# A change to a kernel

A Trainium2 kernel in raw Bass. Each change is traced through the code before it is run; then its result is given, and at the end why.

## The inputs

The reference program's inputs, by name, type and shape:

~~~text
L0_attn_x: float32 [8, 512, 256]
L0_attn_norm_w: float32 [256]
L0_attn_norm_b: float32 [256]
L0_attn_in_w: float32 [256, 1024]
L0_attn_in_b: float32 [1024]
L0_attn_conv_w: float32 [512, 4]
L0_attn_conv_b: float32 [512]
L0_attn_bc_w: float32 [512, 32]
L0_attn_bc_b: float32 [32]
L0_attn_dtr_w: float32 [512, 16]
L0_attn_dtr_b: float32 [16]
L0_attn_dt_w: float32 [16, 512]
L0_attn_dt_b: float32 [512]
L0_attn_out_w: float32 [512, 256]
L0_attn_out_b: float32 [256]
L0_ffn_wqkv: float32 [2, 256, 1536]
L0_ffn_q_scale: float32 [2, 64]
L0_ffn_k_scale: float32 [2, 64]
L0_ffn_wo: float32 [2, 512, 256]
L0_ffn_ln_g: float32 [2, 256]
L0_ffn_ln_b: float32 [2, 256]
L0_ffn_w1: float32 [2, 256, 1364]
L0_ffn_b1: float32 [2, 1364]
L0_ffn_w2: float32 [2, 682, 256]
L0_ffn_b2: float32 [2, 256]
L1_attn_Wq: float32 [256, 1024]
L1_attn_Wk: float32 [256, 1024]
L1_attn_Wv: float32 [256, 1024]
L1_attn_Wf: float32 [256, 1024]
L1_attn_Wb: float32 [256, 16]
L1_attn_A_log: float32 [16]
L1_attn_dt_bias: float32 [1024]
L1_attn_Wg: float32 [256, 1024]
L1_attn_bg: float32 [1024]
L1_attn_Wo: float32 [1024, 256]
L1_attn_norm_w: float32 [64]
L1_ffn_W1: float32 [1024, 256]
L1_ffn_W2: float32 [256, 1024]
L1_ffn_ln_g: float32 [256]
L1_ffn_ln_b: float32 [256]
L1_ffn_router_W: float32 [128, 256]
L1_ffn_router_b: float32 [128]
L1_ffn_raw_U: float32 [128, 256]
L1_ffn_raw_V: float32 [128, 256]
L1_ffn_gamma: float32 [1, 1, 256]
~~~

## The kernel

This version passes the check below. Parts that the changes do not touch are left out, as marked.

~~~python
from contextlib import ExitStack
import numpy as np
import concourse.bass as bass
from concourse import mybir
F32 = mybir.dt.float32
ACT = mybir.ActivationFunctionType
ALU = mybir.AluOpType
AX = mybir.AxisListType.X
P = 128
B, L, H = 8, 512, 256
NT = L // P
HC = H // P
LN_EPS = 1e-5
INNER, NS, CONV, DTR = 512, 16, 4, 16
IC = INNER // P
DEPTH, NH, DH, WIN = 2, 8, 64, 128
FI = NH * DH
FC = FI // P
HID = int(H * 4 * 2 / 3)
UC = -(-HID // P)
LAST = HID - (UC - 1) * P
QK_SCALE = 8.0
LH, LD = 16, 64
KD = LH * LD
KC = KD // P
NB, FF, TOPK, TAU, UNIT_EPS = 128, 1024, 8, 10.0, 1e-6
FFC = FF // P
# ... lines 28 to 44 left out
    after = (i[None, :] > i[:, None]).astype(np.float32)
# ... lines 46 to 51 left out
CONST_AT = {}
# ... lines 53 to 58 left out
    def __init__(self, products, banks, filled, emptied):
        self.banks, self.filled_sem, self.emptied_sem = banks, filled, emptied
        self.place, self.by, self.nth, count = {}, [], [], {}
        for i, (key, engine) in enumerate(products):
            assert key not in self.place, key
            self.place[key] = i
            count[engine] = count.get(engine, 0) + 1
            self.by.append(engine)
            self.nth.append(count[engine])
    def bank(self, key):
        return self.banks[self.place[key] % len(self.banks)]
    def claim(self, pe, key):
        before = self.place[key] - len(self.banks)
        if before >= 0:
            pe.wait_ge(self.emptied_sem[self.by[before]], self.nth[before])
        return self.bank(key)
    def filled(self, eng, key):
        eng.wait_ge(self.filled_sem, self.place[key] + 1)
        return self.bank(key)
    def emptied(self, eng, key):
        i = self.place[key]
        eng.wait_ge(self.emptied_sem[self.by[i]], self.nth[i])
class Chain:
    def __init__(self, eng, sem):
        self.eng, self.sem, self.count = eng, sem, 0
    def __call__(self, instruction):
        self.count += 1
        instruction.then_inc(self.sem, 1)
        self.eng.wait_ge(self.sem, self.count)
def split3(ap, n):
    return ap.rearrange("p (a b) -> p a b", a=n)
def spread(column, shape):
    return column.unsqueeze(2).to_broadcast(shape)
def end_of_turn(eng, arrived, go):
    eng.drain().then_inc(arrived, 1)
    eng.wait_ge(go, 1)
    eng.sem_clear(go)
ATT = [(l, t) for l in range(DEPTH) for t in range(NT)]
PAIRS = FC
STEPS = [(n, c) for n in range(NS) for c in range(IC)]
SEGMENTS = {}
# ... lines 100 to 105 left out
def chunks(segment, place, places=4):
    first, n = SEGMENTS.get(segment, (0, 0))
    per = -(-n // places)
    skip = places - -(-n // per) if n else places
    if place < skip:
        return range(0)
    at = (place - skip) * per
    return range(first + at, first + min(n, at + per))
def segment_rows(segment):
    first, n = SEGMENTS.get(segment, (0, 0))
    return range(first * 2 // IC, (first + n) * 2 // IC)
def score_heads(p):
    return [4 * (p // 2) + 2 * i + p % 2 for i in range(2)]
def block_products():
    out = []
    for l in range(DEPTH):
        out += [(("hT", l, c), "act") for c in range(HC)]
        for t in range(NT):
            out += [(("q", l, t), "dve"), (("k", l, t), "dve"), (("v", l, t), "act"),
                    (("qT", l, t), "act"), (("kT", l, t), "act")]
            out += [(("s", l, t, p), "dve") for p in range(PAIRS)]
            out += [(("pT", l, t, p), "act") for p in range(PAIRS)]
            out += [(("o", l, t), "dve"), (("oT", l, t), "act"), (("wo", l, t), "dve")]
        out += [(("nT", l, c), "act") for c in range(HC)]
        for f in range(UC):
            out += [(("gate", l, f), "act"), (("up", l, f), "dve")]
        out += [(("down", l, t), "dve") for t in range(NT)]
    return out
def ssm_products():
    out = [(("zT", c), "act") for c in range(HC)]
    out += [(("xb", f), "act") for f in range(IC)]
    out += [(("B",), "act"), (("C",), "act"), (("R",), "act")]
    out += [(("dt", c), "dve") for c in range(IC)] + [(("mean",), "dve")]
    for n in range(NS):
        out += [(("Brow", n), "act"), (("Crow", n), "dve")]
    out += [(("z", f), "act") for f in range(IC)] + [(("ssm", t), "dve") for t in range(NT)]
    return out
def stage_one(nc, w, mid, consts):
    with ExitStack() as ctx:
        def sb(name, shape, dt=F32):
            return ctx.enter_context(nc.sbuf_tensor("one_" + name, shape, dt))
        turn_sems = []
        def sem(name, per_turn=True):
            s = ctx.enter_context(nc.semaphore("one_" + name))
            if per_turn:
                turn_sems.append(s)
            return s
        ps = ctx.enter_context(nc.psum_tensor("one_ps", [P, 8, 512], F32))
        ident = sb("ident", [P, P])[:]
# ... lines 155 to 161 left out
        ones = sb("ones", [1, P])
# ... lines 163 to 167 left out
        cols, at = {}, 0
# ... lines 169 to 193 left out
        scratch = sb("scratch", [P, 2, L])
# ... lines 195 to 203 left out
        nmax = sb("nmax", [P, 2, 2])
        rsum = sb("rsum", [P, 2, NH])
        rinv = sb("rinv", [P, NH])
        zT = sb("zT", [P, HC, L])
        xb = sb("xb", [P, IC, L + CONV - 1])
        y = sb("y", [P, IC, L])
        xa = sb("xa", [P, IC, L])
        dt = sb("dt", [P, IC, L])
        bcr = sb("bcr", [NS, 3, L])
        brow = sb("brow", [P, 2, L])
        decay = sb("decay", [P, 4, L])
        st = sb("st", [P, 4, L])
        wload = sem("wload", False)
        setup = sem("setup", False)
        arrived = sem("arrived")
        go = {e: sem("go_" + e, False) for e in ("pe", "act", "dve", "pool")}
        FB = Banks(block_products(), [ps[:, i, :] for i in range(4)], sem("blk_filled"),
                   {"act": sem("blk_act_emptied"), "dve": sem("blk_dve_emptied")})
        MB = Banks(ssm_products(), [ps[:, 4 + i, :] for i in range(4)], sem("ssm_filled"),
                   {"act": sem("ssm_act_emptied"), "dve": sem("ssm_dve_emptied")})
        x_loaded = sem("x_loaded")
        stored = sem("stored")
        shifted = sem("shifted")
        x_again = sem("x_again")
# ... lines 228 to 238 left out
        p_ready = sem("p_ready")
        n_ready = sem("n_ready")
        out_ready = sem("out_ready")
        conv_ready = sem("conv_ready")
        xa_ready = sem("xa_ready")
        pre_ready = sem("pre_ready")
        e_ready = sem("e_ready")
        sp_ready = sem("sp_ready")
        dt_ready = sem("dt_ready")
        decay_ready = sem("decay_ready")
        bx_ready = sem("bx_ready")
        scanned = sem("scanned")
        hc_ready = sem("hc_ready")
        y_added = sem("y_added")
        zs_ready = sem("zs_ready")
        gated_ready = sem("gated_ready")
        def const(name):
            a, n = CONST_AT[name]
            return consts[:, a:a + n]
        weight_loads = [
            (ident, const("ident")), (window[:], const("window")), (rope_table, const("rope")), (in_w[:], w["L0_attn_in_w"].rearrange("(c p) n -> p c n", p=P)),
            (out_w[:], w["L0_attn_out_w"].rearrange("(c p) n -> p c n", p=P)),
            (bc_w[:], w["L0_attn_bc_w"].rearrange("(c p) n -> p c n", p=P)),
# ... lines 262 to 318 left out
        def _(pe):
            def mm(out, lhsT, rhs, first, last):
                return pe.matmul(out, lhsT, rhs, start=first, stop=last)
            def close(product, banks):
                product.then_inc(banks.filled_sem, 1)
            def turn(banks, key, source, n):
                bank = banks.claim(pe, key)
                for i in range(n):
                    last = pe.transpose(bank[:, i * P:(i + 1) * P], source(i), ident)
                close(last, banks)
            def ssm_inputs():
                pe.wait_ge(zn_ready, NT)
                for c in range(HC):
                    turn(MB, ("zT", c), lambda t: xs[:, t, c * P:(c + 1) * P], NT)
                ssm_project("xb", 0)
            def ssm_project(name, first_chunk):
                MB.emptied(pe, ("zT", HC - 1))
                for f in range(IC):
                    bank = MB.claim(pe, (name, f))
                    at = (first_chunk + f) * P
                    for c in range(HC):
                        last = mm(bank, in_w[:, c, at:at + P], zT[:, c, :], c == 0, c == HC - 1)
                    close(last, MB)
            def ssm_rates():
# ... lines 343 to 349 left out
                for c in range(IC):
                    bank = MB.claim(pe, ("dt", c))
                    close(mm(bank, dt_w[:, c * P:(c + 1) * P], bcr[:, 2, :], True, True), MB)
                bank = MB.claim(pe, ("mean",))
                pe.wait_ge(dt_ready, IC)
                for c in range(IC):
                    last = mm(bank[0:NS, :], mean_w[:], dt[:, c, :], c == 0, c == IC - 1)
                close(last, MB)
            def ssm_row(n):
                if n == 0:
                    MB.emptied(pe, ("mean",))
                pick = ident[0:NS, n:n + 1].to_broadcast([NS, P])
                for i, name in enumerate(("Brow", "Crow")):
                    bank = MB.claim(pe, (name, n))
                    close(mm(bank, pick, bcr[:, i, :], True, True), MB)
            def features(l):
                if l == 0:
                    pe.wait_ge(xn_ready, NT)
                else:
                    FB.emptied(pe, ("down", l - 1, NT - 1))
                for c in range(HC):
                    turn(FB, ("hT", l, c), lambda t: xf[:, t, c * P:(c + 1) * P], NT)
            def project(l, t):
                FB.emptied(pe, ("hT", l, HC - 1))
                for i, name in enumerate("qkv"):
                    bank = FB.claim(pe, (name, l, t))
                    for c in range(HC):
                        last = mm(bank, hT[:, c, t * P:(t + 1) * P], wqkv[:, l, c, i * FI:(i + 1) * FI],
                                  c == 0, c == HC - 1)
                    close(last, FB)
            def turn_qk(l, t):
                g = l * NT + t
                for i, name in enumerate(("qT", "kT")):
                    pe.wait_ge(qk_ready, 2 * g + i + 1)
                    turn(FB, (name, l, t), lambda p: qk[:, i, p * P:(p + 1) * P], PAIRS)
            def scores(l, t):
                g = l * NT + t
                FB.emptied(pe, ("kT", l, t))
                for p in range(PAIRS):
                    bank = split3(FB.claim(pe, ("s", l, t, p)), 2)
                    for h, head in enumerate(score_heads(p)):
                        rows = slice(head % 2 * DH, (head % 2 + 1) * DH)
                        for k in range(0 if t else 1, 2):
                            last = mm(bank[:, h, k * P:(k + 1) * P], qT[rows, head // 2, :],
                                      kT[rows, (g + k - 1) % 2, head // 2, :], True, True)
                    close(last, FB)
            def turn_p(l, t):
                g = l * NT + t
                for p in range(PAIRS):
                    bank = FB.claim(pe, ("pT", l, t, p)).rearrange("p (h k q) -> p h k q", h=2, k=2)
                    pe.wait_ge(p_ready, g * PAIRS + p + 1)
                    for h in range(2):
                        for k in range(0 if t else 1, 2):
                            last = pe.transpose(bank[:, h, k, :], sm[:, p % 2, h, k * P:(k + 1) * P], ident)
                    close(last, FB)
            def attend(l, t):
                g = l * NT + t
                bank = FB.claim(pe, ("o", l, t))
                FB.emptied(pe, ("pT", l, t, PAIRS - 1))
                for h in range(NH):
                    for k in range(0 if t else 1, 2):
                        last = mm(bank[:, h * DH:(h + 1) * DH], pT[:, h, k, :],
                                  vv[:, (g + k - 1) % 2, h * DH:(h + 1) * DH], k == 0 or t == 0, k == 1)
                close(last, FB)
            def attend_out(l, t):
                FB.emptied(pe, ("o", l, t))
                turn(FB, ("oT", l, t), lambda c: orow[:, c * P:(c + 1) * P], FC)
                bank = FB.claim(pe, ("wo", l, t))
                FB.emptied(pe, ("oT", l, t))
                for c in range(FC):
                    last = mm(bank[:, 0:H], oT[:, c, :], wo[:, l, c, :], c == 0, c == FC - 1)
                close(last, FB)
            def ffn_in(l):
                pe.wait_ge(n_ready, (l + 1) * NT)
                for c in range(HC):
                    turn(FB, ("nT", l, c), lambda t: xs[:, t, c * P:(c + 1) * P], NT)
            def ffn_hidden(l, f):
                if f == 0:
                    FB.emptied(pe, ("nT", l, HC - 1))
                m = P if f < UC - 1 else LAST
                for name, at in (("gate", HID), ("up", 0)):
                    bank = FB.claim(pe, (name, l, f))
                    for c in range(HC):
                        last = mm(bank[0:m, :], w1[:, l, c, at + f * P:at + f * P + m], hT[:, c, c:c + L],
                                  c == 0, c == HC - 1)
                    close(last, FB)
            def ffn_down(l):
                FB.emptied(pe, ("up", l, UC - 1))
                for t in range(NT):
                    bank = FB.claim(pe, ("down", l, t))
                    for f in range(UC):
                        m = P if f < UC - 1 else LAST + 1
                        last = mm(bank[:, 0:H], u[0:m, f, t * P:(t + 1) * P], w2[0:m, l, f, :],
                                  f == 0, f == UC - 1)
                    close(last, FB)
            def ssm_out():
                pe.wait_ge(gated_ready, IC)
                for t in range(NT):
                    bank = MB.claim(pe, ("ssm", t))[:, 0:H]
                    for c in range(IC):
                        mm(bank, y[:, c, t * P:(t + 1) * P], out_w[:, c, :], c == 0, False)
                    close(mm(bank, ones[:], out_b[:], False, True), MB)
# ... lines 452 to 485 left out
        def _(act):
            def run(out, src, func, **kw):
                return nc.scalar.activation(out, src, func, **kw)
            def ssm_prepare():
# ... lines 490 to 501 left out
                for c in range(IC):
                    MB.emptied(act, ("dt", c))
                    run(dt[:, c, :], dt[:, c, :], ACT.Exp).then_inc(e_ready, 1)
                for c in range(IC):
                    act.wait_ge(e_ready, c + 1)
                    run(dt[:, c, :], dt[:, c, :], ACT.Ln, bias=one[:]).then_inc(sp_ready, 1)
            def take_rows(segment):
                for n in segment_rows(segment):
                    src = MB.filled(act, ("Brow", n))
                    if n >= 2:
                        act.wait_ge(bx_ready, IC * (n - 1))
                    run(brow[:, n % 2, :], src, ACT.Copy).then_inc(MB.emptied_sem["act"], 1)
            def decays(chunk_range):
                for j in chunk_range:
                    for i in (2 * j, 2 * j + 1):
                        n, c = STEPS[i]
                        if i == 0:
                            act.wait_ge(dt_ready, IC)
                        if i >= 4:
                            act.wait_ge(scanned, i - 3)
                        run(decay[:, i % 4, :], dt[:, c, :], ACT.Exp, scale=-(n + 1.0)).then_inc(decay_ready, 1)
            def features(l):
                for c in range(HC):
                    run(hT[:, c, c:c + L], FB.filled(act, ("hT", l, c)), ACT.Copy)\
                        .then_inc(FB.emptied_sem["act"], 1)
            def squares(l, t):
                g = l * NT + t
                for i, name in enumerate("qk"):
                    bank = FB.filled(act, (name, l, t))
                    if 2 * g + i >= 1:
                        act.wait_ge(ssq_ready, 2 * g + i)
                    run(sq, bank, ACT.Square).then_inc(sq_ready, 1)
                bank = FB.filled(act, ("v", l, t))
                run(vv[:, g % 2, :], bank, ACT.Copy).then_inc(FB.emptied_sem["act"], 1)
# ... lines 536 to 541 left out
                def exps(p):
                    act.wait_ge(smax_ready, g * PAIRS + p + 1)
                    for h, head in enumerate(score_heads(p)):
                        s = sm[:, p % 2, h, lo:2 * P]
                        last = run(s, s, ACT.Exp, bias=nmax[:, p % 2, h:h + 1],
                                   accum_out=rsum[:, g % 2, head:head + 1])
                    last.then_inc(p_ready, 1)
                def take(p):
                    src = FB.filled(act, ("pT", l, t, p)).rearrange("p (h k q) -> p h k q", h=2, k=2)
                    k = 0 if t else 1
                    first, last = score_heads(p)
                    run(pT[:, first:last + 1:2, k:2, :], src[:, :, k:2, :], ACT.Copy)\
                        .then_inc(FB.emptied_sem["act"], 1)
# ... lines 555 to 611 left out
        def _(dve):
            chain = Chain(dve, dve_chain)
            norms = [0]
            def tt(out, a, b, op):
                return nc.vector.tensor_tensor(out, a, b, op)
            def norm(src, dst, signal):
# ... lines 618 to 622 left out
                chain(last)
                nc.vector.tensor_scalar(var[:], mv[:, :, 1], LN_EPS, None, ALU.add).then_inc(var_ready, 1)
                norms[0] += 1
                dve.wait_ge(rstd_ready, norms[0])
                for t in range(NT):
                    nc.vector.tensor_scalar(dst[:, t, :], src[:, t, :], mv[:, t, 0:1], rstd[:, t:t + 1],
                                            ALU.subtract, ALU.mult).then_inc(signal, 1)
            def ssm_prepare():
                for k in range(CONV):
# ... lines 632 to 642 left out
                for c in range(IC):
                    nc.vector.tensor_scalar(dt[:, c, :], MB.filled(dve, ("dt", c)), cols["dt_b"][:, c:c + 1],
                                            20.0, ALU.add, ALU.min).then_inc(MB.emptied_sem["dve"], 1)
                for c in range(IC):
                    dve.wait_ge(sp_ready, c + 1)
                    nc.vector.tensor_scalar(dt[:, c, :], dt[:, c, :], 0.001, 0.1, ALU.max, ALU.min)\
                        .then_inc(dt_ready, 1)
                MB.emptied(dve, ("B",))
                tt(bcr[:, 0, :], bcr[:, 0, :], MB.filled(dve, ("mean",))[0:NS, :], ALU.mult)\
                    .then_inc(MB.emptied_sem["dve"], 1)
            def scans(chunk_range):
                for j in chunk_range:
                    pair = (2 * j, 2 * j + 1)
                    for i in pair:
                        dve.wait_ge(decay_ready, i + 1)
                        dve.wait_ge(bx_ready, i + 1)
                        s = st[:, i % 4, :]
                        nc.vector.tensor_tensor_scan(s, decay[:, i % 4, :], s, 0.0, ALU.mult, ALU.add)\
                            .then_inc(scanned, 1)
                    for i in pair:
                        n, c = STEPS[i]
                        crow = MB.filled(dve, ("Crow", n))
                        dve.wait_ge(scanned, i + 1)
                        dst = y[:, c, :] if n == 0 else st[:, i % 4, :]
                        ins = tt(dst, st[:, i % 4, :], crow, ALU.mult)
                        ins.then_inc(MB.emptied_sem["dve"] if c == IC - 1 else hc_ready, 1)
            def rotate(l, t):
                g = l * NT + t
# ... lines 671 to 687 left out
                for i in range(2):
                    rows = qk[:, i, :].rearrange("p (h d) -> p h d", h=NH)
                    dve.wait_ge(rnorm_ready, 2 * g + i + 1)
                    tt(rows, rows, spread(rnorm[:, i, :], [P, NH, DH]), ALU.mult).then_inc(qk_ready, 1)
            def attention(l, t):
                g = l * NT + t
                lo = 0 if t else P
                scans(chunks((l, t), 0))
                for p in range(PAIRS):
# ... lines 697 to 702 left out
                    tt(s, bank[:, :, lo:2 * P], window[:, lo:2 * P].unsqueeze(1)
                       .to_broadcast([P, 2, 2 * P - lo]), ALU.add).then_inc(FB.emptied_sem["dve"], 1)
                    FB.emptied(dve, ("s", l, t, p))
                    nc.vector.tensor_reduce(nmax[:, p % 2, :], s, AX, ALU.max, negate=True).then_inc(smax_ready, 1)
                    if p % 2:
                        scans(chunks((l, t), 1 + p // 2))
# ... lines 709 to 717 left out
            def add_rows(key, t):
                tt(xf[:, t, :], xf[:, t, :], FB.filled(dve, key)[:, 0:H], ALU.add)\
                    .then_inc(FB.emptied_sem["dve"], 1)
            def ffn(l):
# ... lines 722 to 724 left out
                for f in range(UC):
# ... lines 726 to 729 left out
                    nc.vector.scalar_tensor_tensor(
                        out=u[0:m, f, :], in0=bank[0:m, :], scalar=cols["b1"][0:m, at:at + 1],
                        in1=gl[0:m, f % 2, :], op0=ALU.add, op1=ALU.mult).then_inc(FB.emptied_sem["dve"], 1)
                    if f == 2:
                        scans(chunks((l, "ffn"), 1, 2))
                for t in range(NT):
                    add_rows(("down", l, t), t)
            dve.memset(xb[:], 0.0)
            dve.memset(hT[:], 0.0)
            dve.memset(hid[32:64, (UC - 1) * L:UC * L], 1.0)
            dve.memset(zeros[:], 0.0)
            dve.memset(ones[:], 1.0)
            dve.memset(one[:], 1.0)
            dve.memset(neghalf[:], -0.5)
            dve.memset(mean_w[:], 1.0 / INNER)
            dve.wait_ge(wload, 16 * len(weight_loads))
            table = rope_table.rearrange("p (k t d) -> p k t d", k=4, t=NT)
            for l in range(DEPTH):
                for i in range(2):
                    s = scales[:, i, l, :]
                    flip = split3(s, 2)[:, ::-1, :]
                    tt(rope[:, l, 2 * i], table[:, 2 * i], s.unsqueeze(1).to_broadcast([P, NT, DH]), ALU.mult)
                    for t in range(NT):
                        ins = tt(split3(rope[:, l, 2 * i + 1, t], 2), split3(table[:, 2 * i + 1, t], 2), flip,
                                 ALU.mult)
            ins.then_inc(setup, 1)
# ... lines 756 to 783 left out
        def _(pool):
            norms, tiles = [0], [0]
            def inverse_roots():
                norms[0] += 1
                pool.wait_ge(var_ready, norms[0])
                nc.gpsimd.tensor_tensor(rstd[:], var[:], neghalf[:, 0:NT], ALU.pow).then_inc(rstd_ready, 1)
            def inverse_norms(g):
                for i in range(2):
                    pool.wait_ge(ssq_ready, 2 * g + i + 1)
                    nc.gpsimd.tensor_scalar(ssq[:, i, :], ssq[:, i, :], 1e-24, None, ALU.max)\
                        .then_inc(pool_chain, 1)
                    pool.wait_ge(pool_chain, 2 * g + i + 1)
                    nc.gpsimd.tensor_tensor(rnorm[:, i, :], ssq[:, i, :], neghalf[:], ALU.pow)\
                        .then_inc(rnorm_ready, 1)
            def inputs(j):
                for i in (2 * j, 2 * j + 1):
                    n, c = STEPS[i]
                    MB.emptied(pool, ("Brow", n))
                    if i >= 4 + IC:
                        pool.wait_ge(y_added, i - 4 - IC + 1)
                    nc.gpsimd.tensor_tensor(st[:, i % 4, :], brow[:, n % 2, :], xa[:, c, :], ALU.mult)\
                        .then_inc(bx_ready, 1)
            def product_ready(i):
                n, c = STEPS[i]
                if c == IC - 1:
                    MB.emptied(pool, ("Crow", n))
                else:
                    pool.wait_ge(hc_ready, n * (IC - 1) + c + 1)
            def sums(j):
                for i in (2 * j, 2 * j + 1):
                    n, c = STEPS[i]
                    product_ready(i)
                    if n == 0:
                        continue
                    if n >= 2:
                        pool.wait_ge(y_added, i - 2 * IC + 1)
                    nc.gpsimd.tensor_tensor(y[:, c, :], y[:, c, :], st[:, i % 4, :], ALU.add).then_inc(y_added, 1)
            def segment(key, between=None, halfway=None):
                first, n = SEGMENTS.get(key, (0, 0))
                if n:
                    inputs(first)
                if between:
                    between()
                for j in range(first, first + n):
                    if j + 1 < first + n:
                        inputs(j + 1)
                    sums(j)
                    if halfway and j == first + n // 2 - 1:
                        halfway()
            pool.wait_ge(setup, 1)
            with pool.Fori(0, B):
# ... lines 835 to 841 left out
                segment("tail")
                pool.wait_ge(y_added, (NS - 1) * IC)
                for f in range(IC):
                    MB.emptied(pool, ("z", f))
# ... lines 846 to 848 left out
QUAD = 4
HALF = KD // 2
def score_quad(j):
    return [2 * (QUAD * (j // 2) + i) + j % 2 for i in range(QUAD)]
def mixer_products():
    out = [(("xT", c), "act") for c in range(HC)] + [(("nT", c), "act") for c in range(HC)]
    out += [(("r",), "dve")] + [(("q", f), "act") for f in range(KC)]
    out += [(("beta",), "act"), (("hl",), "dve"), (("nq",), "dve")]
    out += [(("h", f), "act") for f in range(FFC)] + [(("hzT",), "act")]
    def keys_values(t):
        return [((name, t, i), "act") for name in "kv" for i in range(2)]
    def finish(t):
        return [(("oT", t, i), "act") for i in range(2)] + [(("y", t), "dve")]
    out += keys_values(0)
    for t in range(NT):
        out += [(("kT", t, i), "act") for i in range(2)]
        out += [(("s", t, j), "dve") for j in range(LH // QUAD)]
        out += finish(t - 1) if t else []
        out += [((name, t, i), "act") for name in "fg" for i in range(2)]
        out += keys_values(t + 1) if t + 1 < NT else []
        out += [(("o", t, i), "dve") for i in range(2)]
        out += [(("u", t, i), "dve") for i in range(2)] if t + 1 < NT else []
    return out + finish(NT - 1)
def stage_two(nc, w, mid, result, consts):
    with ExitStack() as ctx:
        def sb(name, shape, dt=F32):
            return ctx.enter_context(nc.sbuf_tensor("two_" + name, shape, dt))
        turn_sems = []
        def sem(name, per_turn=True):
            s = ctx.enter_context(nc.semaphore("two_" + name))
            if per_turn:
                turn_sems.append(s)
            return s
        ps = ctx.enter_context(nc.psum_tensor("two_ps", [P, 8, 512], F32))
        first = CONST_AT["after"][0]
        cst = sb("cst", [P, _at - first])
        ident_sb = sb("ident", [P, P])
        def const(name):
            a, n = CONST_AT[name]
            return cst[:, a - first:a - first + n]
        ident = ident_sb[:]
        wk, wv, wf, wg, wq = [sb("w" + n, [P, HC, KD]) for n in "kvfgq"]
        wb = sb("wb", [P, HC, LH])
        wo = sb("wo", [P, KC, H])
        w1t = sb("w1t", [P, HC, FF])
        w2t = sb("w2t", [P, FFC, H])
        router = sb("router", [P, HC, NB])
        ubasis = sb("ubasis", [P, H])
        uT = sb("uT", [P, HC, NB])
        vbasis = sb("vbasis", [P, H])
        gamma = sb("gamma", [P, H])
        rows = sb("rows", [1, 2 * KD + NB])
        ones = sb("ones", [1, P])
        one = sb("one", [P, 1])
        neghalf = sb("neghalf", [P, NT * LH])
        col = sb("col", [P, 2 * HC + 1])
        rate = sb("rate", [P, LH + LH // 2])
        decay_s = sb("decay_s", [P, LH, P])
        decay_q = sb("decay_q", [P, LH // 2, P])
        decay_k = sb("decay_k", [P, LH])
        decay_all = sb("decay_all", [P, LH // 2])
        unit = sb("unit", [P, 4])
        xi = sb("xi", [P, NT, H])
        xn = sb("xn", [P, NT, H])
        zn = sb("zn", [P, NT, H])
        xT = sb("xT", [P, HC, L])
        squares = xn[:, 0, :]
        nT = sb("nT", [P, HC, L])
        qT = sb("qT", [P, KC, L])
        big = sb("big", [P, KC, L])
        beta = sb("beta", [P, NT, LH])
        qnorm = sb("qnorm", [P, NT, LH])
        r = sb("r", [P, NT, NB])
        rest = zn[:, :, 0:NB]
        alpha = zn[:, :, NB:2 * NB]
        top = sb("top", [P, NT, TOPK])
        mass = sb("mass", [P, 4, NT])
        hzT = nT[:, 0, :]
        k = sb("k", [P, 2, KD])
        v = sb("v", [P, 2, KD])
        vt = sb("vt", [P, KD])
        sqs = sb("sqs", [P, KD])
        kn = sb("kn", [P, LH])
        on = sb("on", [P, LH])
# ... lines 933 to 935 left out
        g = sb("g", [P, KD])
        gate = sb("gate", [P, KD])
        state = sb("state", [P, LH // 2, LD])
        o = sb("o", [P, KD])
        oT = sb("oT", [P, KC, P])
        stat = sb("stat", [P, NT, 6])
        mv = sb("mv", [P, NT, 2])
        var = sb("var", [P, NT])
        rstd = sb("rstd", [P, NT])
        wload = sem("wload", False)
        memset_done = sem("memset_done", False)
        prep = {e: sem("prep_" + e, False) for e in ("act", "dve", "pool", "pe")}
        arrived = sem("arrived")
        go = {e: sem("go_" + e, False) for e in ("pe", "act", "dve", "pool")}
        BK = Banks(mixer_products(), [ps[:, i, :] for i in range(8)], sem("filled"),
                   {"act": sem("act_emptied"), "dve": sem("dve_emptied")})
        x_loaded = sem("x_loaded")
        stored = sem("stored")
        dve_chain = sem("dve_chain")
        pool_chain = sem("pool_chain")
        var_ready = sem("var_ready")
        rstd_ready = sem("rstd_ready")
# ... lines 958 to 979 left out
        def wide(name):
            return w[name].rearrange("(c p) n -> p c n", p=P)
# ... lines 982 to 998 left out
        LOADED = 16 * len(weight_loads)
# ... lines 1000 to 1019 left out
        def _(pe):
            def mm(out, lhsT, rhs, first, last):
                return pe.matmul(out, lhsT, rhs, start=first, stop=last)
            def close(product):
                product.then_inc(BK.filled_sem, 1)
            def turn(key, source, n):
                bank = BK.claim(pe, key)
                for i in range(n):
                    last = pe.transpose(bank[:, i * P:(i + 1) * P], source(i), ident)
                close(last)
            def columns(name, weights, src, n):
                for f in range(n):
                    bank = BK.claim(pe, (name, f))
                    for c in range(HC):
                        last = mm(bank, weights[:, c, f * P:(f + 1) * P], src[:, c, :], c == 0, c == HC - 1)
                    close(last)
            def token_rows(key, t, weights, bias=None):
                bank = BK.claim(pe, key)
                for c in range(HC):
                    last = mm(bank, xT[:, c, t * P:(t + 1) * P], weights[:, c, :], c == 0,
                              c == HC - 1 and bias is None)
                if bias is not None:
                    last = mm(bank, ones[:], bias, False, True)
                close(last)
            def routing():
                BK.emptied(pe, ("nT", HC - 1))
                bank = BK.claim(pe, ("r",))
                for t in range(NT):
                    at = slice(t * P, (t + 1) * P)
                    for c in range(HC):
                        mm(bank[:, at], nT[:, c, at], router[:, c, :], c == 0, False)
                    last = mm(bank[:, at], ones[:], rows[:, 2 * KD:], False, True)
                close(last)
            def small_products():
                bank = BK.claim(pe, ("beta",))
                for t in range(NT):
                    for c in range(HC):
                        last = mm(bank[:, t * LH:(t + 1) * LH], xT[:, c, t * P:(t + 1) * P], wb[:, c, :],
                                  c == 0, c == HC - 1)
                close(last)
                bank = BK.claim(pe, ("hl",))
                for t in range(NT):
                    at = slice(t * P, (t + 1) * P)
                    for c in range(HC):
                        last = mm(bank[:, at], xT[:, c, at], uT[:, c, :], c == 0, c == HC - 1)
                close(last)
                bank = BK.claim(pe, ("nq",))
                pe.wait_ge(qsq_ready, KC)
                for t in range(NT):
                    for j in range(KC):
                        at = t * LH + 2 * j
                        last = mm(bank[:, at:at + 2], big[:, j, t * P:(t + 1) * P], const("heads"), True, True)
                close(last)
            def keys_values(t):
                for name, weights in (("k", wk), ("v", wv)):
                    for i in range(2):
                        token_rows((name, t, i), t, weights[:, :, i * HALF:(i + 1) * HALF])
            def finish(t):
                pe.wait_ge(o_ready, t + 1)
                for i in range(2):
                    turn(("oT", t, i), lambda c: o[:, (4 * i + c) * P:(4 * i + c + 1) * P], 4)
                bank = BK.claim(pe, ("y", t))[:, 0:H]
                at = slice(t * P, (t + 1) * P)
                BK.emptied(pe, ("oT", t, 1))
                for f in range(FFC):
                    mm(bank, big[:, f, at], w2t[:, f, :], f == 0, False)
                for c in range(KC):
                    mm(bank, oT[:, c, :], wo[:, c, :], False, False)
                close(mm(bank, hzT[:, at], vbasis[:], False, True))
# ... lines 1089 to 1094 left out
            with pe.Fori(0, B):
# ... lines 1096 to 1110 left out
                for t in range(NT):
# ... lines 1112 to 1114 left out
                        turn(("kT", t, i), lambda c: k[:, t % 2, (4 * i + c) * P:(4 * i + c + 1) * P], 4)
                    BK.emptied(pe, ("kT", t, 1))
                    for j in range(LH // QUAD):
                        bank = BK.claim(pe, ("s", t, j))
                        for i, h in enumerate(score_quad(j)):
                            part = slice(h % 2 * LD, (h % 2 + 1) * LD)
                            last = mm(bank[:, i * P:(i + 1) * P], kT[part, h // 2, :], qT[part, h // 2, at],
                                      True, True)
                        close(last)
                    if t:
                        finish(t - 1)
                    for name, weights, b0 in (("f", wf, 0), ("g", wg, KD)):
                        for i in range(2):
                            token_rows((name, t, i), t, weights[:, :, i * HALF:(i + 1) * HALF],
                                       rows[:, b0 + i * HALF:b0 + (i + 1) * HALF])
                    if t + 1 < NT:
                        keys_values(t + 1)
                    pe.wait_ge(v_ready, t + 1)
                    BK.emptied(pe, ("s", t, LH // QUAD - 1))
                    if t:
                        pe.wait_ge(qd_ready, t)
                        BK.emptied(pe, ("u", t - 1, 1))
                    for i in range(2):
                        bank = BK.claim(pe, ("o", t, i))
                        part = slice(i * LD, (i + 1) * LD)
                        for j in range(LH // 2):
                            out, h = bank[:, j * LD:(j + 1) * LD], 2 * j + i
                            if t:
                                mm(out, qd[part, j, :], state[part, j, :], True, False)
                            last = mm(out, sm[:, h, :], v[:, t % 2, h * LD:(h + 1) * LD], t == 0, True)
                        close(last)
# ... lines 1146 to 1156 left out
        def _(act):
            def run(out, src, func, **kw):
                return nc.scalar.activation(out, src, func, **kw)
            def take(dst, key, func, **kw):
                src = BK.filled(act, key)
                if len(dst.shape) == 3:
                    src = src[:, 0:dst.shape[1] * dst.shape[2]].rearrange("p (a b) -> p a b", a=dst.shape[1])
                run(dst, src, func, **kw).then_inc(BK.emptied_sem["act"], 1)
            def keys_values(t):
                if t >= 2:
                    BK.filled(act, ("u", t - 2, 1))
                for name, dst in (("k", k), ("v", v)):
                    for i in range(2):
                        take(dst[:, t % 2, i * HALF:(i + 1) * HALF], (name, t, i), ACT.Silu)
            def finish(t):
                if t:
                    BK.filled(act, ("y", t - 1))
                for i in range(2):
                    take(oT[:, 4 * i:4 * i + 4, :], ("oT", t, i), ACT.Copy)
# ... lines 1176 to 1190 left out
            with act.Fori(0, B):
# ... lines 1192 to 1204 left out
                for f in range(FFC):
                    take(big[:, f, :], ("h", f), ACT.Gelu)
                take(hzT, ("hzT",), ACT.Copy)
                keys_values(0)
                for t in range(NT):
                    if t:
                        BK.filled(act, ("s", t - 1, LH // QUAD - 1))
                    for i in range(2):
                        take(kT[:, 4 * i:4 * i + 4, :], ("kT", t, i), ACT.Copy)
                    if t:
                        finish(t - 1)
                        BK.emptied(act, ("o", t - 1, 1))
                    for i in range(2):
                        take(g[:, i * HALF:(i + 1) * HALF], ("f", t, i), ACT.Sigmoid)
                    if t:
                        act.wait_ge(gated, t)
                    for i in range(2):
                        take(gate[:, i * HALF:(i + 1) * HALF], ("g", t, i), ACT.Sigmoid)
                    if t + 1 < NT:
                        keys_values(t + 1)
                finish(NT - 1)
                end_of_turn(act, arrived, go["act"])
        @block.vector
        def _(dve):
            chain = Chain(dve, dve_chain)
            norms = [0]
            def tt(out, a, b, op):
                return nc.vector.tensor_tensor(out, a, b, op)
            def by_head(ap):
                return ap.rearrange("p (h d) -> p h d", d=LD)
            def norm(src, dst, signal):
# ... lines 1236 to 1240 left out
                chain(last)
                nc.vector.tensor_scalar(var[:], mv[:, :, 1], LN_EPS, None, ALU.add).then_inc(var_ready, 1)
                norms[0] += 1
                dve.wait_ge(rstd_ready, norms[0])
                for t in range(NT):
                    nc.vector.tensor_scalar(dst[:, t, :], src[:, t, :], mv[:, t, 0:1], rstd[:, t:t + 1],
                                            ALU.subtract, ALU.mult).then_inc(signal, 1)
            def route():
                nc.vector.tensor_scalar(r[:], split3(BK.filled(dve, ("r",)), NT), -TAU, TAU, ALU.max, ALU.min)\
# ... lines 1250 to 1269 left out
                BK.emptied(dve, ("hl",))
                tt(rest, rest, spread(mass[:, 3, :], [P, NT, NB]), ALU.mult).then_inc(hz_ready, 1)
            def add_result(t):
                tt(xi[:, t, :], xi[:, t, :], BK.filled(dve, ("y", t))[:, 0:H], ALU.add)\
                    .then_inc(BK.emptied_sem["dve"], 1)
            def output_sums(t):
                dve.wait_ge(osq_ready, t + 1)
                nc.vector.reduce_sum(on[:], by_head(sqs[:]), AX).then_inc(osum_ready, 1)
            def output_norm(t):
                dve.wait_ge(gated, t + 1)
                dve.wait_ge(on_ready, t + 1)
                tt(by_head(o[:]), by_head(o[:]), spread(on[:], [P, LH, LD]), ALU.mult).then_inc(o_ready, 1)
            dve.memset(one[:], 1.0)
            dve.memset(ones[:], 1.0)
            dve.memset(neghalf[:], -0.5).then_inc(memset_done, 1)
            dve.wait_ge(wload, LOADED)
            dve.wait_ge(prep["act"], 3)
            nc.vector.tensor_scalar(rate[:], rate[:], -1.0, -1e30, ALU.mult, ALU.max).then_inc(prep["dve"], 1)
            nc.vector.tensor_scalar(unit[:, 2:4], unit[:, 0:2], UNIT_EPS * UNIT_EPS, None, ALU.max)\
                .then_inc(prep["dve"], 1)
            nc.vector.tensor_scalar(rows[:, 0:KD], rows[:, 0:KD], -1.0, None, ALU.mult)
            nc.vector.tensor_scalar(wo[:], wo[:], col[:, 2 * HC:2 * HC + 1], None, ALU.mult)
            dve.wait_ge(prep["pool"], 1)
            nc.vector.scalar_tensor_tensor(out=vbasis[:], in0=vbasis[:], scalar=unit[:, 1:2], in1=gamma[:],
                                           op0=ALU.mult, op1=ALU.mult)
            nc.vector.tensor_scalar(ubasis[:], ubasis[:], unit[:, 0:1], None, ALU.mult).then_inc(prep["dve"], 1)
            dve.wait_ge(prep["pe"], 1)
            nc.vector.tensor_copy(uT[:], ps[:, 0, 0:HC * NB].rearrange("p (c n) -> p c n", c=HC))\
                .then_inc(prep["dve"], 1)
            dve.wait_ge(prep["dve"], 4)
            dve.wait_ge(prep["pool"], 2)
            with dve.Fori(0, B):
# ... lines 1302 to 1307 left out
                nc.vector.tensor_scalar(qnorm[:].rearrange("p t h -> p (t h)"), BK.filled(dve, ("nq",))[:, 0:NT * LH],
                                        1e-24, None, ALU.max).then_inc(BK.emptied_sem["dve"], 1)
                for t in range(NT):
                    if t:
# ... lines 1312 to 1355 left out
        def _(pool):
            steps = Chain(pool, pool_chain)
            norms = [0]
            def tt(out, a, b, op):
                return nc.gpsimd.tensor_tensor(out, a, b, op)
            def by_head(ap):
                return ap.rearrange("p (h d) -> p h d", d=LD)
            def inverse_roots():
                norms[0] += 1
                pool.wait_ge(var_ready, norms[0])
                tt(rstd[:], var[:], neghalf[:, 0:NT], ALU.pow).then_inc(rstd_ready, 1)
            def output_squares(t):
                BK.emptied(pool, ("o", t, 1))
                tt(sqs[:], o[:], o[:], ALU.mult).then_inc(osq_ready, 1)
            def output_gates(t):
                pool.wait_ge(osq_ready, t + 1)
                BK.emptied(pool, ("g", t, 1))
                tt(o[:], o[:], gate[:], ALU.mult).then_inc(gated, 1)
                pool.wait_ge(osum_ready, t + 1)
                steps(nc.gpsimd.tensor_scalar(on[:], on[:], 1.0 / LD, 1e-5, ALU.mult, ALU.add))
                tt(on[:], on[:], neghalf[:, 0:LH], ALU.pow).then_inc(on_ready, 1)
# ... lines 1377 to 1382 left out
            with pool.Fori(0, B):
# ... lines 1384 to 1386 left out
                for f in range(KC):
                    BK.emptied(pool, ("q", f))
                    tt(big[:, f, :], qT[:, f, :], qT[:, f, :], ALU.mult).then_inc(qsq_ready, 1)
                BK.emptied(pool, ("nq",))
                flat = qnorm[:].rearrange("p t h -> p (t h)")
# ... lines 1392 to 1418 left out
def kernel(**inputs):
# ... lines 1420 to 1423 left out
    def given(name, value):
        a = np.ascontiguousarray(value)
        arrays[f"in_{name}"] = a
        aps[name] = nc.dram_tensor(f"in_{name}", a.shape, mybir.dt.from_np(a.dtype), kind="ExternalInput").ap()
# ... lines 1428 to 1434 left out
    mid = nc.dram_tensor("mid", (B, L, H), F32, kind="Internal").ap()
    result = nc.dram_tensor("result", (B, L, H), F32, kind="ExternalOutput").ap()
# ... lines 1437 to 1441 left out
~~~

## The check

Each version is built for the chip and then run in the instruction-level simulator with its race detector on. The run must end, and the outputs must be finite and agree with the reference within bounds. A version can fail by a data race, a semaphore race, a deadlock, NaN or inf, wrong values, a read of memory that it has not written, or a refusal by the build. The simulator fills memory that was never written with NaN and refuses most reads of bytes that still belong to an earlier tile.

## Change 1, to the kernel above

~~~diff
--- before.py
+++ after.py
@@ -3,6 +3,7 @@
 import concourse.bass as bass
 from concourse import mybir
 F32 = mybir.dt.float32
+BF16 = mybir.dt.bfloat16
 ACT = mybir.ActivationFunctionType
 ALU = mybir.AluOpType
 AX = mybir.AxisListType.X
@@ -11,6 +12,7 @@
 NT = L // P
 HC = H // P
 LN_EPS = 1e-5
+PART_ROWS = 65
 INNER, NS, CONV, DTR = 512, 16, 4, 16
 IC = INNER // P
 DEPTH, NH, DH, WIN = 2, 8, 64, 128
@@ -210,6 +212,10 @@
         xa = sb("xa", [P, IC, L])
         dt = sb("dt", [P, IC, L])
         bcr = sb("bcr", [NS, 3, L])
+        rounded = bcr[:, 2, :].bitcast(BF16).rearrange("p (i t) -> p i t", i=2)
+        left = scratch[0:NS]
+        bc3 = sb("bc3", [64 + NS, 2, L], BF16)
+        pick3 = sb("pick3", [64 + NS, NS], BF16)
         brow = sb("brow", [P, 2, L])
         decay = sb("decay", [P, 4, L])
         st = sb("st", [P, 4, L])
@@ -245,6 +251,7 @@
         e_ready = sem("e_ready")
         sp_ready = sem("sp_ready")
         dt_ready = sem("dt_ready")
+        bc_split = sem("bc_split")
         decay_ready = sem("decay_ready")
         bx_ready = sem("bx_ready")
         scanned = sem("scanned")
@@ -357,11 +364,11 @@
                 close(last, MB)
             def ssm_row(n):
                 if n == 0:
-                    MB.emptied(pe, ("mean",))
-                pick = ident[0:NS, n:n + 1].to_broadcast([NS, P])
+                    pe.wait_ge(bc_split, 1)
+                pick = pick3[:, n:n + 1].to_broadcast([64 + NS, P])
                 for i, name in enumerate(("Brow", "Crow")):
                     bank = MB.claim(pe, (name, n))
-                    close(mm(bank, pick, bcr[:, i, :], True, True), MB)
+                    close(mm(bank, pick, bc3[:, i, :], True, True), MB)
             def features(l):
                 if l == 0:
                     pe.wait_ge(xn_ready, NT)
@@ -650,6 +657,13 @@
                 MB.emptied(dve, ("B",))
                 tt(bcr[:, 0, :], bcr[:, 0, :], MB.filled(dve, ("mean",))[0:NS, :], ALU.mult)\
                     .then_inc(MB.emptied_sem["dve"], 1)
+                MB.emptied(dve, ("mean",))
+                rows = bcr[:, 0:2, :]
+                chain(nc.vector.tensor_copy(bc3[0:NS], rows))
+                chain(tt(left, rows, bc3[0:NS], ALU.subtract))
+                chain(nc.vector.tensor_copy(rounded, left))
+                nc.vector.tensor_copy(bc3[32:32 + NS], rounded)
+                tt(bc3[64:64 + NS], left, rounded, ALU.subtract).then_inc(bc_split, 1)
             def scans(chunk_range):
                 for j in chunk_range:
                     pair = (2 * j, 2 * j + 1)
@@ -738,11 +752,15 @@
             dve.memset(hT[:], 0.0)
             dve.memset(hid[32:64, (UC - 1) * L:UC * L], 1.0)
             dve.memset(zeros[:], 0.0)
+            dve.memset(bc3[:], 0.0)
+            dve.memset(pick3[:], 0.0)
             dve.memset(ones[:], 1.0)
             dve.memset(one[:], 1.0)
             dve.memset(neghalf[:], -0.5)
             dve.memset(mean_w[:], 1.0 / INNER)
             dve.wait_ge(wload, 16 * len(weight_loads))
+            for i in range(3):
+                nc.vector.tensor_copy(pick3[32 * i:32 * i + NS, :], ident[0:NS, 0:NS])
             table = rope_table.rearrange("p (k t d) -> p k t d", k=4, t=NT)
             for l in range(DEPTH):
                 for i in range(2):
@@ -863,9 +881,9 @@
     for t in range(NT):
         out += [(("kT", t, i), "act") for i in range(2)]
         out += [(("s", t, j), "dve") for j in range(LH // QUAD)]
-        out += finish(t - 1) if t else []
         out += [((name, t, i), "act") for name in "fg" for i in range(2)]
         out += keys_values(t + 1) if t + 1 < NT else []
+        out += finish(t - 1) if t else []
         out += [(("o", t, i), "dve") for i in range(2)]
         out += [(("u", t, i), "dve") for i in range(2)] if t + 1 < NT else []
     return out + finish(NT - 1)
@@ -897,8 +915,8 @@
         uT = sb("uT", [P, HC, NB])
         vbasis = sb("vbasis", [P, H])
         gamma = sb("gamma", [P, H])
-        rows = sb("rows", [1, 2 * KD + NB])
-        ones = sb("ones", [1, P])
+        bias3 = sb("bias3", [PART_ROWS, 2 * KD + NB], BF16)
+        ones = sb("ones", [PART_ROWS, P], BF16)
         one = sb("one", [P, 1])
         neghalf = sb("neghalf", [P, NT * LH])
         col = sb("col", [P, 2 * HC + 1])
@@ -916,6 +934,8 @@
         nT = sb("nT", [P, HC, L])
         qT = sb("qT", [P, KC, L])
         big = sb("big", [P, KC, L])
+        rows = big[0:1].rearrange("p c t -> p (c t)")[:, 0:2 * KD + NB]
+        rounded = xn[0:1].rearrange("p t h -> p (t h)").bitcast(BF16)[:, 0:HALF]
         beta = sb("beta", [P, NT, LH])
         qnorm = sb("qnorm", [P, NT, LH])
         r = sb("r", [P, NT, NB])
@@ -1048,7 +1068,7 @@
                     at = slice(t * P, (t + 1) * P)
                     for c in range(HC):
                         mm(bank[:, at], nT[:, c, at], router[:, c, :], c == 0, False)
-                    last = mm(bank[:, at], ones[:], rows[:, 2 * KD:], False, True)
+                    last = mm(bank[:, at], ones[:], bias3[:, 2 * KD:], False, True)
                 close(last)
             def small_products():
                 bank = BK.claim(pe, ("beta",))
@@ -1121,14 +1141,14 @@
                             last = mm(bank[:, i * P:(i + 1) * P], kT[part, h // 2, :], qT[part, h // 2, at],
                                       True, True)
                         close(last)
-                    if t:
-                        finish(t - 1)
                     for name, weights, b0 in (("f", wf, 0), ("g", wg, KD)):
                         for i in range(2):
                             token_rows((name, t, i), t, weights[:, :, i * HALF:(i + 1) * HALF],
-                                       rows[:, b0 + i * HALF:b0 + (i + 1) * HALF])
+                                       bias3[:, b0 + i * HALF:b0 + (i + 1) * HALF])
                     if t + 1 < NT:
                         keys_values(t + 1)
+                    if t:
+                        finish(t - 1)
                     pe.wait_ge(v_ready, t + 1)
                     BK.emptied(pe, ("s", t, LH // QUAD - 1))
                     if t:
@@ -1212,7 +1232,6 @@
                     for i in range(2):
                         take(kT[:, 4 * i:4 * i + 4, :], ("kT", t, i), ACT.Copy)
                     if t:
-                        finish(t - 1)
                         BK.emptied(act, ("o", t - 1, 1))
                     for i in range(2):
                         take(g[:, i * HALF:(i + 1) * HALF], ("f", t, i), ACT.Sigmoid)
@@ -1222,6 +1241,8 @@
                         take(gate[:, i * HALF:(i + 1) * HALF], ("g", t, i), ACT.Sigmoid)
                     if t + 1 < NT:
                         keys_values(t + 1)
+                    if t:
+                        finish(t - 1)
                 finish(NT - 1)
                 end_of_turn(act, arrived, go["act"])
         @block.vector
@@ -1281,13 +1302,21 @@
                 tt(by_head(o[:]), by_head(o[:]), spread(on[:], [P, LH, LD]), ALU.mult).then_inc(o_ready, 1)
             dve.memset(one[:], 1.0)
             dve.memset(ones[:], 1.0)
+            dve.memset(bias3[:], 0.0)
             dve.memset(neghalf[:], -0.5).then_inc(memset_done, 1)
             dve.wait_ge(wload, LOADED)
             dve.wait_ge(prep["act"], 3)
             nc.vector.tensor_scalar(rate[:], rate[:], -1.0, -1e30, ALU.mult, ALU.max).then_inc(prep["dve"], 1)
             nc.vector.tensor_scalar(unit[:, 2:4], unit[:, 0:2], UNIT_EPS * UNIT_EPS, None, ALU.max)\
                 .then_inc(prep["dve"], 1)
-            nc.vector.tensor_scalar(rows[:, 0:KD], rows[:, 0:KD], -1.0, None, ALU.mult)
+            chain(nc.vector.tensor_scalar(rows[:, 0:KD], rows[:, 0:KD], -1.0, None, ALU.mult))
+            for at in range(0, 2 * KD + NB, HALF):
+                cut = slice(at, min(at + HALF, 2 * KD + NB))
+                piece = rounded[:, 0:cut.stop - cut.start]
+                for i in range(3):
+                    chain(nc.vector.tensor_copy(piece, rows[:, cut]))
+                    chain(nc.vector.tensor_copy(bias3[32 * i:32 * i + 1, cut], piece))
+                    chain(tt(rows[:, cut], rows[:, cut], piece, ALU.subtract))
             nc.vector.tensor_scalar(wo[:], wo[:], col[:, 2 * HC:2 * HC + 1], None, ALU.mult)
             dve.wait_ge(prep["pool"], 1)
             nc.vector.scalar_tensor_tensor(out=vbasis[:], in0=vbasis[:], scalar=unit[:, 1:2], in1=gamma[:],
~~~

### Trace

1. Hunks in order.
   - The top of the file adds `BF16` and `PART_ROWS`. Stage one adds views `rounded` (over `bcr[:, 2, :]`) and `left` (over `scratch[0:NS]`), tiles `bc3` and `pick3`, and semaphore `bc_split`.
   - `ssm_row` multiplies `pick3` by `bc3`, 80 rows deep. DVE `ssm_prepare` splits B and C into three bf16 parts. Setup adds two memsets and three copies.
   - Stage two moves `finish(t - 1)` behind f, g, k, v in the product list, on PE and on ACT.
   - `rows` becomes a view of `big`. `bias3` [65, 2176] bf16 and bf16 `ones` are added, and `rounded` is a view of `xn`.
   - DVE preparation now calls `chain(...)` before the turn loop.

2. Space. Stage one grows by 2*512*2 = 2048 bytes for `bc3` and 32 for `pick3`. Stage two drops 8704 + 512 bytes and adds 4352 + 256. Growth is small, so no total is formed.

3. Shapes in the split. `bcr[:, 2, :]` holds 512 fp32, so 1024 bf16 as [16, 2, 512], which matches `left` and `bc3[0:NS]`. Parts start at partitions 0, 32 and 64, all legal quadrant starts. The two-input instructions read `rows` with `bc3[0:NS]`, and `left` with `rounded`, each pair starting at partition 0, so the quadrant warning in the Trainium skill "VectorE: DVE Perf Modes" does not arise. Gap rows 16-31 and 48-63 are zeroed in both operands. The matmul writes fp32 [128, 512], one bank.

4. Does `rounded` overwrite the R rows while PE reads them? DVE has passed `MB.filled(dve, ("mean",))`, and mean is closed after all four dt products. Matmuls complete in program order, so those reads are over. `MB.emptied(dve, ("mean",))` also orders the B product before the split reads it. The chained instructions wait on each other. The last, unchained copy into `bc3[32:48]` is followed by the increment of `bc_split` on the subtract. DVE is a strict FIFO, and other printed signals here, such as `chain(last)` in `norm`, rely on the last instruction of a run in the same way. These two write disjoint partitions.

5. Is `left` safe against other users of `scratch`? Its aliases lie in lines 195 to 203, and the PE turn order is left out too. Whether ACT's `sq` shares those bytes cannot be read from the page. This stays undecided.

6. Stage two order. The products at t = 1 are kT 2, s 4, f 2, g 2, k and v 4, oT 2, y, o 2, u 2. PE issues them in that order, and ACT takes kT, f, g, k/v, oT in that order, so the nth counts match for "act". For "dve" the relative order s, y, o, u is unchanged. Does ACT wait for something behind `finish`? `BK.emptied(act, ("o", t - 1, 1))` and `gated >= t` come from turn step t-1, before `finish`. `keys_values(2)` waits for none of y; at t + 1 = 2 it waits for filled u(0, 1), issued at the end of step 0. `o` is transposed by PE before it issues the o products of t, so the new o cannot overwrite it. No cycle appears in the printed lines; the DVE body is left out at 1312 to 1355.

7. The bias parts. `rows` spans 2176 of the 4096 elements of `big`'s row 0. It is read only in preparation; `big` is first written inside the loop by Pool, after its preparation waits. The pieces start at 0, 512, 1024, 1536 and 2048, with widths 512 four times and 128. Bias rows 0, 32 and 64 are written and the rest is zero. DVE waits for `prep["act"]` at 3 before using `xn`'s bytes; the ACT preparation that uses `squares` is partly unseen. The 65-row `ones` contracts to the sum of three parts. The later increments of `prep["dve"]` follow these chained writes.

8. The chain count is run by hand. `chain = Chain(dve, dve_chain)` starts at 0. Each call does `self.count += 1`, attaches an increment and waits for `self.count`. Preparation calls it once for the negation, then 5 pieces * 3 parts * 3 instructions = 45 times. At `with dve.Fori(0, B):` the Python count is 46 and the semaphore is 46.

9. What does the loop body wait for? The body is traced once, so its numbers are constants. `norm` contains the printed `chain(last)`; with nothing chained earlier and no reset of the count in the hidden lines, its number is 47, and any later one is larger. In turn 0 the semaphore goes from 46 to 47 and the wait is met.

10. What is the semaphore in turn 1? `dve_chain = sem("dve_chain")` uses `per_turn=True`, so it is appended to `turn_sems`. The turn ends through `end_of_turn` with `arrived` and `go`. The clearing code is left out, but the name, the flag and the fixed waits of every other per-turn semaphore (for instance `o_ready, t + 1`) point to a clear to 0 each turn. `wload`, `memset_done`, `prep` and `go` are the ones marked False.

11. So, without such a reset, in turn 1 the first chained instruction raises `dve_chain` from 0 to 1, and DVE then waits for at least 47. Only DVE's own later chained instructions raise it, and they sit behind the wait. Is the count reset anywhere? The printed lines just before `Fori` hold only waits, and the diff touches no `count`. In the earlier version nothing printed before the loop called `chain`, so the first wait was 1 and matched a cleared semaphore. Unless the hidden lines reset the count, DVE stops, `var_ready` is not raised, Pool, PE and ACT starve, and the sync side never sees all arrivals.

12. Stage one also gains chain calls, three per turn, but inside `ssm_prepare`; its printed preparation calls none. If that call is inside the turn, the counts restart correctly.

13. Weighing. The unseen alias of `scratch` is only possible trouble in stage one. The chain mismatch occurs on every schedule from the second turn of stage two, given the per-turn clear and no reset of the count in the hidden lines. The forecast is a hang.

Verdict before the run: it deadlocks (chance of passing: 4 in 100).

### Result

The version failed with a data race.

~~~text
RaceCondition: Single-core race (core 0)
WRITE(one_pick3) without proper synchronization with prior op WRITE(one_pick3) which is DVE instruction #6, but this WRITE is only synchronized with DVE instructions through #0.
Prior Instruction I-1799 : DVE Memset out=[dt.uint32@one_pick3_set:[[8, 80], [1, 8]]] mode=Const constant=0 
Current Instruction I-1805 : DVE TensorCopy wait:S[one_wload]>=704 out=[dt.bfloat16@one_pick3_set:[[16, 16], [1, 16]]] in=[dt.float32@one_ident_set:[[128, 16], [1, 16]]] 
~~~

## Trying a fix

The message sets the prior op I-1799, the memset of `pick3` over 80 rows, against I-1805, the first copy of `ident` into rows 0-15. That memset is the sixth printed, matching DVE instruction #6; the copy waits only for `wload` at 704, raised by loads, so it knows DVE only through #0. Change 1 added both writes without a signal between them. The repair must make DVE wait for the memset; `setup` cannot carry this, as its first count already releases Pool. Stage two has the same slip: `bias3` is zeroed, then copied into, without a printed wait on `memset_done`. Separately, the 46 preparation calls offset `dve_chain`, likely cleared each turn, against the waits of the loop. Those calls need an uncleared semaphore of their own.

~~~diff
--- before.py
+++ after.py
@@ -222,4 +222,5 @@
         wload = sem("wload", False)
         setup = sem("setup", False)
+        pick_zeroed = sem("pick_zeroed", False)
         arrived = sem("arrived")
         go = {e: sem("go_" + e, False) for e in ("pe", "act", "dve", "pool")}
@@ -754,5 +755,5 @@
             dve.memset(zeros[:], 0.0)
             dve.memset(bc3[:], 0.0)
-            dve.memset(pick3[:], 0.0)
+            dve.memset(pick3[:], 0.0).then_inc(pick_zeroed, 1)
             dve.memset(ones[:], 1.0)
             dve.memset(one[:], 1.0)
@@ -760,4 +761,5 @@
             dve.memset(mean_w[:], 1.0 / INNER)
             dve.wait_ge(wload, 16 * len(weight_loads))
+            dve.wait_ge(pick_zeroed, 1)
             for i in range(3):
                 nc.vector.tensor_copy(pick3[32 * i:32 * i + NS, :], ident[0:NS, 0:NS])
@@ -965,4 +967,5 @@
         wload = sem("wload", False)
         memset_done = sem("memset_done", False)
+        bias_chain = sem("bias_chain", False)
         prep = {e: sem("prep_" + e, False) for e in ("act", "dve", "pool", "pe")}
         arrived = sem("arrived")
@@ -1305,4 +1308,6 @@
             dve.memset(bias3[:], 0.0)
             dve.memset(neghalf[:], -0.5).then_inc(memset_done, 1)
+            dve.wait_ge(memset_done, 1)
+            split = Chain(dve, bias_chain)
             dve.wait_ge(wload, LOADED)
             dve.wait_ge(prep["act"], 3)
@@ -1310,12 +1315,12 @@
             nc.vector.tensor_scalar(unit[:, 2:4], unit[:, 0:2], UNIT_EPS * UNIT_EPS, None, ALU.max)\
                 .then_inc(prep["dve"], 1)
-            chain(nc.vector.tensor_scalar(rows[:, 0:KD], rows[:, 0:KD], -1.0, None, ALU.mult))
+            split(nc.vector.tensor_scalar(rows[:, 0:KD], rows[:, 0:KD], -1.0, None, ALU.mult))
             for at in range(0, 2 * KD + NB, HALF):
                 cut = slice(at, min(at + HALF, 2 * KD + NB))
                 piece = rounded[:, 0:cut.stop - cut.start]
                 for i in range(3):
-                    chain(nc.vector.tensor_copy(piece, rows[:, cut]))
-                    chain(nc.vector.tensor_copy(bias3[32 * i:32 * i + 1, cut], piece))
-                    chain(tt(rows[:, cut], rows[:, cut], piece, ALU.subtract))
+                    split(nc.vector.tensor_copy(piece, rows[:, cut]))
+                    split(nc.vector.tensor_copy(bias3[32 * i:32 * i + 1, cut], piece))
+                    split(tt(rows[:, cut], rows[:, cut], piece, ALU.subtract))
             nc.vector.tensor_scalar(wo[:], wo[:], col[:, 2 * HC:2 * HC + 1], None, ALU.mult)
             dve.wait_ge(prep["pool"], 1)
~~~

DVE passes `pick_zeroed` only after the memset, and `memset_done` orders the `bias3` copies in the same way. `bias_chain` reaches 46 once and is never waited on in a turn, so `dve_chain` starts each turn at the count its waits expect. Two semaphores are added and no tile. The remaining risk is a hidden fault: `left` shares the bytes of `scratch`, whose other users are left out, and the moved `finish` meets unprinted DVE lines. A pass is somewhat likely. Chance of passing: 62 in 100.

The patched version passed the check.

The run confirms that the patched version, which was not run on a chip, has no race at `pick3`. The wait on `pick_zeroed` cures it and keeps the whole change. The run does not prove the `memset_done` wait or `bias_chain` necessary, since no run tested either alone. The try was wrong to say that stage two has the same slip. In change 1 the negation of `rows` and the copy into `piece` follow the `bias3` memset on DVE's in-order queue, and `chain` waits for each before the first copy into `bias3`. Those waits cover the memset too, as the increment on the `neghalf` memset does, so the `memset_done` wait is an addition that this pair did not need. That `dve_chain` is cleared each turn rests on left-out lines too.

## Why change 1 failed

The deciding rule comes from the message: program order on DVE does not order two writes to the same bytes, and a wait covering the first, or an explicit drain, is needed. Before the change `pick3` did not exist; `pick` was a view of `ident`, which the first entry of `weight_loads` fills, and a wait on `wload` covers that load.

On a chip, harm is unlikely. "VectorE: DVE Perf Modes" in the Trainium skill measures a stale read straight after a write, and says that one intervening DVE operation removes it. Here four memsets (`ones`, `one`, `neghalf`, `mean_w`) stand between. It measures no write after write, and this was not run on a chip.

The trace in hindsight. No step visited the `pick3` pair. Step 1 lists "two memsets and three copies", and step 3 stops at "Gap rows 16-31 and 48-63 are zeroed in both operands", without asking what orders the copy behind the memset. Step 4's "DVE is a strict FIFO" may have suggested that queue order is enough. The printed `Chain` class, which waits after each instruction, and `dve.wait_ge(wload, ...)` as the only wait between the two writes showed otherwise. Step 12 saw that the stage-one preparation calls no chain and drew nothing from it.

Steps 8 to 11 name a hang that no run showed and that would need a count that no left-out line resets: the race stopped the first run, and the patched version counts its preparation on `bias_chain`. Step 13 forecast that hang as the failure, although stage one's preparation was never cleared of races. Step 5 left `scratch` undecided; the patched version keeps that view and passes.

To carry over. When a change zeroes a whole tile and then fills part of it on the same DVE queue, find the wait that covers the memset, on its own signal or on that of a later DVE compute instruction, or an explicit drain between the two. A wait on DMA loads that were not themselves ordered behind the memset does not cover it. The same holds for any two DVE writes to the same bytes.
